# A change to a kernel

A Trainium2 kernel in Tile for eight cores. Each change is traced through the code before it is run; then its result is given, and at the end why.

## The inputs

From the reference program:

~~~python
kernel_name = 'mk_conv_preact_d2_conv_nchw512_e6a6fe'
~~~

The reference program's inputs, by name, type and shape, before any split over the cores:

~~~text
x: bfloat16 [16, 512, 64, 64]
L0_conv_K_w: bfloat16 [49, 512]
L0_conv_K_b: bfloat16 [49]
L0_conv_conv0_w: bfloat16 [512, 512]
L0_conv_conv0_b: bfloat16 [512]
L0_conv_ln_w: bfloat16 [512, 7, 7]
L0_conv_ln_b: bfloat16 [512, 7, 7]
L0_conv_conv1_w: bfloat16 [512, 512]
L0_conv_conv1_b: bfloat16 [512]
L1_conv_WA: bfloat16 [128, 512]
L1_conv_bA: bfloat16 [128]
L1_conv_WB: bfloat16 [128, 512]
L1_conv_bB: bfloat16 [128]
L1_conv_WV: bfloat16 [128, 512]
L1_conv_bV: bfloat16 [128]
L1_conv_WR: bfloat16 [512, 128]
L1_conv_bR: bfloat16 [512]
~~~

## The kernel

This version passes the check below.

~~~python
import numpy as np
from concourse import bass, mybir
from concourse.replica_groups import get_cc_xor_peer_info
F32 = mybir.dt.float32
BF = mybir.dt.bfloat16
ALU = mybir.AluOpType
ACTF = mybir.ActivationFunctionType
AX = mybir.AxisListType
N_CORES = 8
NB = 2
CB = 4
HW = 4096
KK = 49
def input_shard_spec():
    return {"x": (("core_a", "core_b", "hbm"), None, None, None)}
def bc(ap, *shape):
    return ap.to_broadcast(list(shape))
def kernel(tc, ins, outs):
    nc = tc.nc
    out = outs[0].rearrange("b (k p) h w -> b k p (h w)", p=128)
    xin = ins["x"].rearrange("b (k p) h w -> b k p (h w)", p=128)
    eye_np = np.eye(128, dtype=np.float32)
    grp_np = np.kron(np.eye(8), np.ones((16, 16))).astype(np.float32) / 16.0
    m8_np = np.tile(np.eye(8, dtype=np.float32), (16, 1))
    eye_d = nc.inline_tensor(eye_np, name="eyec")
    grp_d = nc.inline_tensor(grp_np, name="grpc")
    m8_d = nc.inline_tensor(m8_np, name="m8c")
    from contextlib import ExitStack
    with ExitStack() as es:
        cst = es.enter_context(tc.sbuf_pool(name="cst", bufs=1))
        big = es.enter_context(tc.sbuf_pool(name="big", bufs=1))
        wrk = es.enter_context(tc.sbuf_pool(name="wrk", bufs=2))
        ps = es.enter_context(tc.psum_pool(name="ps", bufs=1))
        dram = es.enter_context(tc.tile_pool(name="dram", bufs=1, space=bass.MemoryType.DRAM))
        es.enter_context(nc.allow_non_contiguous_dma(reason="small weight loads"))
        ND = 5
        land0 = dram.tile([7, ND, 128, HW // 2], BF, name="land0")
        land1 = [dram.tile([7, 128, HW // 2], BF, name=f"land1{i}") for i in range(3)]
        groups = [list(range(8))]
        def collective(shared, n):
            return tc.collective(replica_groups=groups, shared_outs=shared, sems=n, alternate_barrier_sems=True)
        held = ExitStack()
        es.enter_context(held)
        cc_now = [held.enter_context(collective([land0[:]], ND))]
        def ptile(shape, dt, tag, bufs):
            return ps.tile(shape, dt, name=tag, tag=tag, bufs=bufs)
        eye = cst.tile([128, 128], BF, name="eye")
        eyef = cst.tile([128, 128], F32, name="eyef")
        grp = cst.tile([128, 128], F32, name="grp")
        m8 = cst.tile([128, 8], F32, name="m8")
        grpn = cst.tile([128, 128], F32, name="grpn")
        junk = cst.tile([128, 1024], BF, name="junk")
        zero = cst.tile([128, 1], BF, name="zero")
        nc.vector.memset(zero[:], 0.0)
        onesf = cst.tile([128, 128], F32, name="onesf")
        onesb = cst.tile([128, 128], BF, name="onesb")
        allf = cst.tile([128, 128], F32, name="allf")
        xs_t = [big.tile([128, CB, HW], BF, name=f"x{b}") for b in range(NB)]
        kw_nt = wrk.tile([KK, 512], BF, name="kw_nt", tag="xT", bufs=2)
        nc.sync.dma_start(out=eyef[:], in_=eye_d[:, :])
        nc.sync.dma_start(out=xs_t[0][:, 3, :], in_=xin[0, 3])
        nc.sync.dma_start(out=xs_t[0][:, 0, :], in_=xin[0, 0])
        nc.sync.dma_start(out=grp[:], in_=grp_d[:, :])
        nc.sync.dma_start(out=kw_nt[:], in_=ins["L0_conv_K_w"][:, :])
        nc.sync.dma_start(out=xs_t[0][:, 1, :], in_=xin[0, 1])
        nc.sync.dma_start(out=xs_t[0][:, 2, :], in_=xin[0, 2])
        st_a = big.tile([128, HW], BF, name="st_a", tag="cvn", bufs=2)
        st_b = big.tile([128, 8 * 7 * 64], BF, name="st_b", tag="D", bufs=2)
        kw_n = kw_nt[:]
        w_n = [st_a[:, 2048 * i:2048 * (i + 1)].rearrange("p (o c) -> p o c", c=512) for i in range(2)]
        wabv_n = st_b[:, 512:2048].rearrange("p (i c) -> p i c", c=512)
        wr_n = st_b[:, 2048:2560].rearrange("p (o c) -> p o c", c=128)
        nc.sync.dma_start(out=m8[:], in_=m8_d[:, :])
        for i, wn in enumerate(("L0_conv_conv0_w", "L0_conv_conv1_w")):
            nc.sync.dma_start(out=w_n[i], in_=ins[wn].rearrange("(o p) c -> p o c", p=128))
        def colvec(name):
            t = cst.tile([128, 4], BF, name=name + "_b")
            nc.sync.dma_start(out=t[:], in_=ins[name][:].rearrange("(k p) -> p k", p=128))
            f = cst.tile([128, 4], F32, name=name + "_f")
            nc.vector.tensor_copy(f[:], t[:])
            return f
        b0 = colvec("L0_conv_conv0_b")
        b1 = colvec("L0_conv_conv1_b")
        bR = colvec("L1_conv_bR")
        lnw = cst.tile([128, 4, KK], BF, name="lnw")
        lnb = cst.tile([128, 4, KK], BF, name="lnb")
        nc.sync.dma_start(out=lnw[:], in_=ins["L0_conv_ln_w"].rearrange("(k p) i j -> p k (i j)", p=128))
        nc.sync.dma_start(out=lnb[:], in_=ins["L0_conv_ln_b"].rearrange("(k p) i j -> p k (i j)", p=128))
        babv = cst.tile([1, 384], BF, name="babv")
        for i, n in enumerate(("L1_conv_bA", "L1_conv_bB", "L1_conv_bV")):
            nc.sync.dma_start(out=babv[:, i * 128:(i + 1) * 128], in_=ins[n][:].rearrange("(a m) -> a m", a=1))
        for i, wn in enumerate(("L1_conv_WA", "L1_conv_WB", "L1_conv_WV")):
            nc.sync.dma_start(out=wabv_n[:, i], in_=ins[wn][:, :])
        nc.sync.dma_start(out=wr_n, in_=ins["L1_conv_WR"].rearrange("(o p) c -> p o c", p=128))
        for k in range(CB):
            nc.sync.dma_start(out=xs_t[1][:, k, :], in_=xin[1, k])
        nc.vector.tensor_scalar(grpn[:], grp[:], 1.0 / HW, None, ALU.mult)
        nc.vector.tensor_copy(eye[:], eyef[:])
        nc.vector.memset(onesf[:], 1.0)
        epst = cst.tile([128, 1], F32, name="epst")
        nc.vector.memset(epst[:], 1e-5)
        nc.vector.memset(onesb[:], 1.0)
        nc.vector.memset(allf[:], 1.0 / 128.0)
        def transposed(nat, rows, cols, dst_slice):
            nblk = (cols + 127) // 128
            t = ptile([128, 4, 128], BF, "tp", 2)
            for j in range(nblk):
                nc.tensor.transpose(t[:, j, :rows], nat[:, j * 128:(j + 1) * 128], eye[:rows, :rows])
            nc.scalar.copy(dst_slice, t[:, :nblk, :rows])
        kwT = cst.tile([128, 4, KK], BF, name="kwT")
        w0T = cst.tile([128, 4, 512], BF, name="w0T")
        w1T = cst.tile([128, 4, 512], BF, name="w1T")
        wabvT = cst.tile([128, 4, 384], BF, name="wabvT")
        wrT = cst.tile([128, 512], BF, name="wrT")
        ET = mybir.EngineType
        es.enter_context(tc.manual_schedule(engines={ET.PE, ET.Activation, ET.DVE, ET.SP, ET.Pool}))
        transposed(kw_n, KK, 512, kwT[:])
        def conv_weights():
            for i, dst in enumerate((w0T, w1T)):
                for o in range(4):
                    transposed(w_n[i][:, o], 128, 512, dst[:, :, o * 128:(o + 1) * 128])
        def late_weights():
            for i in range(3):
                transposed(wabv_n[:, i], 128, 512, wabvT[:, :, i * 128:(i + 1) * 128])
            for o in range(4):
                transposed(wr_n[:, o], 128, 128, wrT[:, o * 128:(o + 1) * 128].rearrange("p (a f) -> p a f", a=1))
        def stats_mm(t2, n, gmat):
            pst = ptile([128, 2, n], F32, "tp", 2)
            nc.tensor.matmul(pst[:].rearrange("p a n -> p (a n)"), gmat, t2.rearrange("p a n -> p (a n)"), start=True, stop=True)
            return pst
        def stats_fin(pst, n, m_out, r_out, tagp):
            nc.vector.tensor_copy(m_out, pst[:, 0])
            var = wrk.tile([128, n], F32, name=tagp + "var")
            nc.vector.tensor_tensor(var[:], m_out, m_out, ALU.mult)
            nc.vector.tensor_tensor(var[:], pst[:, 1], var[:], ALU.subtract)
            nc.vector.tensor_scalar(var[:], var[:], 0.0, 1e-5, ALU.max, ALU.add)
            I32 = mybir.dt.int32
            y = wrk.tile([128, n], F32, name=tagp + "y")
            w = wrk.tile([128, n], F32, name=tagp + "w")
            nc.vector.tensor_scalar(y[:].bitcast(I32), var[:].bitcast(I32), 1, None, ALU.arith_shift_right)
            nc.vector.tensor_scalar(y[:].bitcast(I32), y[:].bitcast(I32), -1, 0x5F3759DF, ALU.mult, ALU.add)
            nc.vector.tensor_scalar(var[:], var[:], -0.5, None, ALU.mult)
            for it in range(4):
                nc.vector.tensor_tensor(w[:], y[:], y[:], ALU.mult)
                nc.vector.tensor_tensor(w[:], w[:], var[:], ALU.mult)
                nc.vector.scalar_tensor_tensor(r_out if it == 3 else y[:], w[:], 1.5, y[:], ALU.add, ALU.mult)
        def moments(t2, j, mv):
            nc.vector.tensor_copy(t2[:, 0, j:j + 1], mv[:, 0:1])
            nc.vector.scalar_tensor_tensor(t2[:, 1, j:j + 1], mv[:, 0:1], mv[:, 0:1], mv[:, 1:2], ALU.mult, ALU.add)
        zrow = cst.tile([1, 98], BF, name="zrow")
        nc.vector.memset(zrow[:], 0.0)
        PW = 68
        NR = 9
        PL = NR * PW
        RUN = 8 * PW + 4
        def load(S, k):
            x, m4 = S["x"], S["m4"]
            xp = big.tile([128, 8, NR, PW], BF, name="xp", tag="xp", bufs=2)
            xr = x[:, k, :].rearrange("p (j e w) -> p e j w", e=8, w=64)
            nc.vector.tensor_copy(xp[:, 3:8, 0:8, 4:], xr[:, 0:5])
            nc.vector.tensor_copy(xp[:, 0:3, 1:9, 4:], xr[:, 5:8])
            mk = m4[:, k:k + 1]
            for dst in (xp[:, :, :, 0:4], xp[:, 0:3, 0, 4:], xp[:, 3:8, 8, 4:]):
                zb = bc(zero[:].rearrange("p (a b) -> p a b", a=1) if len(dst.shape) == 3
                        else zero[:].rearrange("p (a b c) -> p a b c", a=1, b=1), *dst.shape)
                nc.vector.tensor_scalar(dst, zb, mk, None, ALU.add)
            xpf = xp[:].rearrange("p a r w -> p (a r w)")
            xs = big.tile([128, 16 * RUN + 8], BF, name="xs", tag="xs", bufs=2)
            def parts(s0, s1):
                for s in range(s0, s1):
                    o0 = (s % 8) * PL + (s // 8) * PW
                    nc.sync.dma_start(out=xs[8 * s:8 * s + 8, :16 * RUN], in_=xpf[:, o0:o0 + RUN])
            return xs, parts
        def taps(S, k, hh):
            GS = S["GS"]
            D = big.tile([128, 8 * 7, 8, 8], BF, name="D", tag="D", bufs=2)
            src = GS[:112, (k * 16 + hh * 8) * 98:(k * 16 + hh * 8 + 8) * 98].rearrange("p (a t) -> p a t", t=14)[:, :, 0:8]
            for c in range(8):
                nc.vector.tensor_scalar(D[:112, :, c, :], src, m8[:112, c:c + 1], None, ALU.mult)
            return D
        def gn1(b, S):
            x = xs_t[b]
            S["t2"] = t2 = wrk.tile([128, 2, CB], F32, name="s1t2")
            if b == 0:
                sa = wrk.tile([128, 2, 4], F32, name="s1sa", bufs=1)
                for i in range(4):
                    for t in range(2):
                        nc.scalar.activation(junk[:], x[:, 3, i * 1024:(i + 1) * 1024], (ACTF.Copy, ACTF.Square)[t],
                                             accum_out=sa[:, t, i:i + 1])
            for k in range(3 if b == 0 else CB):
                st = wrk.tile([128, 8, 6], F32, name="s1st")
                for j in range(8):
                    nc.vector.bn_stats(st[:, j, :], x[:, k, j * 512:(j + 1) * 512])
                    yield
                mv = wrk.tile([128, 2], F32, name="s1mv")
                nc.vector.bn_aggr(mv[:], st[:].rearrange("p a b -> p (a b)"))
                moments(t2, k, mv)
            if b == 0:
                nc.vector.tensor_reduce(t2[:, :, 3], sa[:], AX.X, ALU.add)
                nc.vector.tensor_scalar(t2[:, :, 3], t2[:, :, 3], 1.0 / HW, None, ALU.mult)
        def fill(g, n):
            for _ in range(n):
                next(g, None)
        def front(b, S, more=None):
            x = xs_t[b]
            S["x"] = x
            t2 = S["t2"]
            S["m4"] = m4 = wrk.tile([128, CB], F32, name="m4")
            r4 = wrk.tile([128, CB], F32, name="r4")
            kws = wrk.tile([128, CB, KK], BF, name="kws", bufs=1)
            gt = dram.tile([8 * 64 * 98 + 98], BF, name="gtaps", bufs=2)
            nc.sync.dma_start(out=gt[8 * 64 * 98:].rearrange("(p f) -> p f", p=1), in_=zrow[:])
            G = wrk.tile([128, CB, 7, 14], BF, name="G", bufs=1)
            nc.vector.memset(G[:, :, :, 0:7], 0.0)
            xTs = {}
            def trans(jj):
                tp = ptile([128, 2, 512], BF, "tp", 2)
                for j in range(2):
                    n0 = (jj * 2 + j) * 128
                    for k in range(CB):
                        nc.tensor.transpose(tp[:, j, k * 128:(k + 1) * 128], x[:, k, n0:n0 + 128], eye[:])
                if b == 0:
                    if jj % 8 == 0:
                        xTs["h"] = big.tile([128, 8, 2, 512], BF, name="xTw", tag="xs", bufs=2)
                    xT = xTs["h"][:, jj % 8]
                else:
                    xT = wrk.tile([128, 2, 512], BF, name="xT", tag="xT", bufs=2)[:]
                nc.scalar.copy(xT, tp[:])
                return xT
            if b == 0:
                xT_l = [trans(jj) for jj in range(4)]
            pst = stats_mm(t2[:], CB, grp[:])
            yield 0.5
            stats_fin(pst, CB, m4[:], r4[:], "s1")
            for k in range(CB):
                nc.vector.tensor_scalar(kws[:, k, :], kwT[:, k, :], r4[:, k:k + 1], None, ALU.mult)
            yield 1
            if b == 0:
                xT_l += [trans(jj) for jj in range(4, 8)]
                fill(more, 6)
            L = big.tile([128, 32, KK], F32, name="L", tag="xp", bufs=2)
            for jj in range(4):
                pk = ptile([128, 8, KK], F32, "lg", 3)
                for j in range(8):
                    n0 = (jj * 8 + j) * 128
                    for k in range(CB):
                        nc.tensor.matmul(pk[:, j, :], x[:, k, n0:n0 + 128], kws[:, k, :], start=k == 0, stop=k == 3)
                nc.scalar.copy(L[:, jj * 8:(jj + 1) * 8, :], pk[:])
                yield 0.75
            if b == 0:
                xT_l += [trans(jj) for jj in range(8, 10)]
            m1 = wrk.tile([128, KK], F32, name="m1", bufs=1)
            nc.vector.tensor_reduce(m1[:], L[:].rearrange("p j k -> p k j"), AX.X, ALU.max)
            yield 1.5
            if b == 0:
                xT_l += [trans(jj) for jj in range(10, 14)]
            pm = ptile([KK, 128], F32, "lg", 3)
            nc.tensor.transpose(pm[:], m1[:], eyef[:])
            m49 = wrk.tile([KK, 1], F32, name="m49")
            nc.vector.tensor_reduce(m49[:], pm[:], AX.X, ALU.max)
            dm = wrk.tile([KK, KK], F32, name="dm", bufs=1)
            nc.vector.tensor_scalar(dm[:], eyef[:KK, :KK], m49[:], None, ALU.mult)
            yield 1
            pb = ptile([128, KK], F32, "lg", 3)
            nc.tensor.matmul(pb[:], onesf[:KK, :], dm[:], start=True, stop=True)
            if b == 0:
                xT_l += [trans(jj) for jj in range(14, 16)]
            mb = wrk.tile([128, KK], F32, name="mb", bufs=1)
            nc.vector.tensor_copy(mb[:], pb[:])
            nc.vector.tensor_tensor(L[:], L[:], bc(mb[:].rearrange("p (a k) -> p a k", a=1), 128, 32, KK), ALU.subtract)
            P = wrk.tile([128, 32, KK], BF, name="P", bufs=1)
            nc.scalar.activation(P[:], L[:], ACTF.Exp)
            yield 1.5
            if b == 0:
                conv_weights()
                fill(more, 14)
            else:
                yield None
            tagn = ("lg", 3) if b == 0 else ("cv", 2)
            acc = ptile([128, 5, KK], F32, *(("acc", 1) if b == 0 else tagn))
            xT_n = None if b == 0 else trans(0)
            for jj in range(16):
                xT = xT_l[jj] if b == 0 else xT_n
                if b == 1 and jj < 15:
                    xT_n = trans(jj + 1)
                for j in range(2):
                    jt = jj * 2 + j
                    for k in range(CB):
                        nc.tensor.matmul(acc[:, k, :], xT[:, j, k * 128:(k + 1) * 128], P[:, jt, :],
                                         start=jt == 0 and k == 0, stop=jt == 31, skip_group_check=True)
                    nc.tensor.matmul(acc[:, 4, :], onesb[:], P[:, jt, :], start=False, stop=jt == 31,
                                     skip_group_check=True)
                yield 0.5
            rs = wrk.tile([128, KK], F32, name="rs", bufs=1)
            nc.vector.reciprocal(rs[:], acc[:, 4, :])
            fm = wrk.tile([128, CB, KK], F32, name="fm", bufs=1)
            nc.vector.tensor_tensor(fm[:], acc[:, :4, :], bc(rs[:].rearrange("p (a k) -> p a k", a=1), 128, CB, KK), ALU.mult)
            f = wrk.tile([128, CB, KK], BF, name="f", bufs=1)
            for k in range(CB):
                nc.vector.tensor_scalar(f[:, k, :], fm[:, k, :], m4[:, k:k + 1], r4[:, k:k + 1], ALU.subtract, ALU.mult)
            S["xs0"], parts = load(S, 0)
            parts(0, 14)
            yield 2
            ph = ptile([128, CB, KK], F32, *tagn)
            for o in range(CB):
                for k in range(CB):
                    nc.tensor.matmul(ph[:, o, :], w0T[:, k, o * 128:(o + 1) * 128], f[:, k, :], start=k == 0, stop=k == 3)
            h = wrk.tile([128, CB, KK], F32, name="h", bufs=1)
            nc.vector.tensor_tensor(h[:], ph[:], bc(b0[:].rearrange("p (k a) -> p k a", a=1), 128, CB, KK), ALU.add)
            st = wrk.tile([128, 6], F32, name="lst")
            nc.vector.bn_stats(st[:], h[:].rearrange("p a b -> p (a b)"))
            mv = wrk.tile([128, 2], F32, name="lmv")
            nc.vector.bn_aggr(mv[:], st[:])
            t2 = wrk.tile([128, 2, 1], F32, name="lt2")
            moments(t2, 0, mv)
            yield 2
            g = wrk.tile([128, 1], F32, name="lgm")
            r = wrk.tile([128, 1], F32, name="lgr")
            pst = stats_mm(t2[:], 1, allf[:])
            stats_fin(pst, 1, g[:], r[:], "l")
            nc.vector.tensor_scalar(h[:], h[:], g[:, 0:1], r[:], ALU.subtract, ALU.mult)
            nc.vector.tensor_tensor(h[:], h[:], lnw[:], ALU.mult)
            nc.vector.tensor_tensor(h[:], h[:], lnb[:], ALU.add)
            hr = wrk.tile([128, CB, KK], BF, name="hr", bufs=1)
            nc.vector.tensor_scalar(hr[:], h[:], 0.0, None, ALU.max)
            yield 2.5
            pg = ptile([128, CB, KK], F32, *tagn)
            for o in range(CB):
                for k in range(CB):
                    nc.tensor.matmul(pg[:, o, :], w1T[:, k, o * 128:(o + 1) * 128], hr[:, k, :], start=k == 0, stop=k == 3)
            gf = wrk.tile([128, CB, KK], F32, name="gf", bufs=1)
            nc.vector.tensor_tensor(gf[:], pg[:], bc(b1[:].rearrange("p (k a) -> p k a", a=1), 128, CB, KK), ALU.add)
            for dy in range(7):
                nc.vector.tensor_tensor(G[:, :, :, 13 - dy], gf[:, :, 7 * dy:7 * dy + 7],
                                        bc(r4[:].rearrange("p (k a) -> p k a", a=1), 128, CB, 7), ALU.mult)
            gtv = gt[:8 * 64 * 98].rearrange("(c k g t) -> c k g t", c=8, k=CB, g=16)
            for k in range(CB):
                nc.sync.dma_start(out=gtv[:, k], in_=G[:, k].rearrange("p w t -> p (w t)"))
            S["cy"] = cy = wrk.tile([128, CB], F32, name="cy")
            nc.vector.tensor_reduce(cy[:], G[:].rearrange("p k a w -> p k (a w)"), AX.X, ALU.add)
            nc.vector.scalar_tensor_tensor(cy[:], cy[:], -1.0, m4[:], ALU.mult, ALU.mult)
            if b == 0:
                fill(more, 40)
            yield 2
            S["GS"] = GS = big.tile([128, 64 * 98], BF, name="GS")
            for s in range(14):
                o0 = 13 - s
                (nc.gpsimd if b == 0 and s % 2 else nc.sync).dma_start(
                    out=GS[8 * s:8 * s + 8, :], in_=gt[o0:o0 + 8 * 64 * 98].rearrange("(c f) -> c f", c=8))
            if b == 0:
                late_weights()
            yield 1
        def gn2(S, k0, k1):
            n = k1 - k0
            if k0 == 0:
                S["ws"] = wrk.tile([128, CB, 384], BF, name="ws", bufs=1)
                S["nm"] = wrk.tile([128, CB], BF, name="nm")
            ws, nm = S["ws"], S["nm"]
            t2 = wrk.tile([128, 2, n], F32, name=f"s2t2{n}")
            nc.vector.tensor_reduce(t2[:, 0], S["ysum"][:, k0:k1], AX.X, ALU.add)
            nc.vector.tensor_reduce(t2[:, 1], S["yss"][:, k0:k1], AX.X, ALU.add)
            m = wrk.tile([128, n], F32, name=f"s2m{n}")
            r = wrk.tile([128, n], F32, name=f"s2r{n}")
            pst = stats_mm(t2[:], n, grpn[:])
            stats_fin(pst, n, m[:], r[:], f"s2{n}")
            for k in range(k0, k1):
                nc.vector.tensor_scalar(ws[:, k, :], wabvT[:, k, :], r[:, k - k0:k - k0 + 1], None, ALU.mult)
            nc.vector.tensor_scalar(nm[:, k0:k1], m[:], -1.0, None, ALU.mult)
        def finish_steps(S, k, cvn):
            x, cy, ysum, yss = S["x"], S["cy"], S["ysum"], S["yss"]
            xv = x[:, k, :].rearrange("p (r u w) -> p u r w", u=8, w=64)
            cv = cvn[:].rearrange("p (u r w) -> p u r w", u=8, w=64)
            def square(i):
                for u in (2 * i, 2 * i + 1):
                    nc.scalar.activation(junk[:, :512].rearrange("p (r w) -> p r w", w=64), xv[:, u], ACTF.Square, accum_out=yss[:, k, u:u + 1])
            for i in range(4):
                for u in (2 * i, 2 * i + 1):
                    nc.vector.scalar_tensor_tensor(xv[:, u], cv[:, u], cy[:, k:k + 1], xv[:, u], ALU.add, ALU.add,
                                                   accum_out=ysum[:, k, u:u + 1])
                if i:
                    square(i - 1)
                yield
            square(3)
            if k == 2:
                gn2(S, 0, 3)
        def conv(SS):
            items = [(S, k) for S in SS for k in range(CB)]
            xs_n = SS[0]["xs0"]
            Dn = taps(SS[0], 0, 0)
            fin = iter(())
            yield
            for it, (S, k) in enumerate(items):
                nxt = items[it + 1] if it + 1 < len(items) else None
                xs = xs_n
                cvn = big.tile([128, HW], BF, name="cvn", tag="cvn", bufs=2)
                for G2 in range(8):
                    if G2 % 4 == 0:
                        D = Dn
                    if G2 == 0:
                        Dn = taps(S, k, 1)
                    if G2 == 1 and nxt:
                        xs_n, parts = load(*nxt)
                    if G2 >= 2 and k > 0:
                        next(fin, None)
                    elif G2 in (2, 3):
                        fill(fin, 2 if G2 == 2 else 3)
                    if G2 == 6 and nxt:
                        Dn2 = taps(*nxt, 0)
                    pc = ptile([128, 512], F32, "cv", 2)
                    for w in range(7):
                        for t in range(2):
                            g = 2 * G2 + t
                            st = g * RUN + w + 1
                            nc.tensor.matmul(
                                pc[64 * t:64 * t + 64, :],
                                D[:112, (g % 8) * 7 + w].rearrange("p c u -> p (c u)"),
                                xs[:112, st:st + 8 * PW].rearrange("p (r w) -> p r w", w=PW)[:, :, :64],
                                start=w == 0, stop=w == 6, tile_position=(0, 64 * t), skip_group_check=True)
                    stg = wrk.tile([128, 512], BF, name="stg", bufs=3)
                    nc.scalar.copy(stg[:], pc[:])
                    if 1 <= G2 <= 3 and nxt:
                        parts(5 * G2 - 5, min(5 * G2, 14))
                    for t in range(2):
                        g = 2 * G2 + t
                        (nc.gpsimd if S is SS0 else nc.sync).dma_start(out=cvn[g:128:16, :], in_=stg[64 * t:64 * t + 64, :])
                    if G2 == 7 and nxt:
                        Dn = Dn2
                    yield
                fin = finish_steps(S, k, cvn)
            SS[0]["conv_done"] = True
            for _ in fin:
                yield
        brow = cst.tile([128, 384], BF, name="brow")
        nc.vector.memset(brow[:], 0.0)
        def back(b, S):
            y, ws, nm = S["x"], S["ws"], S["nm"]
            pqs = {}
            def logits(step, k0, k1):
                if k0 == 0:
                    tag, n = ("cv", 2) if b == 1 and step % 5 >= 3 else ("lg", 3)
                    pqs[step] = ptile([128, 3, 128], F32, tag, n)
                pqf = pqs[step][:].rearrange("p a b -> p (a b)")
                for k in range(k0, k1):
                    nc.tensor.matmul(pqf, y[:, k, step * 128:(step + 1) * 128], ws[:, k, :], start=k == 0, stop=False)
            ahead = 5 if b == 1 else 3
            for step in range(ahead):
                logits(step, 0, 3)
            yield 0
            gn2(S, 3, 4)
            yield 1
            def bias_row():
                pbr = ptile([1, 384], F32, "tp", 2)
                for k in range(CB):
                    nc.tensor.matmul(pbr[:], nm[:, k:k + 1], ws[:, k, :], start=k == 0, stop=k == 3)
                nc.vector.tensor_tensor(brow[0:1, :], pbr[:], babv[:], ALU.add)
            yield 0.5
            V = big.tile([128, HW], BF, name="V", tag="xp", bufs=2)
            pgd = ptile([128, 128], F32, "acc", 1)
            st = {}
            vns = {}
            for step in range(35):
                if step < 32:
                    logits(step, 3 if step < ahead else 0, 4)
                    pq = pqs.pop(step)
                    pqf = pq[:].rearrange("p a b -> p (a b)")
                    if step == 0:
                        bias_row()
                    nc.tensor.matmul(pqf, onesb[:], brow[:], start=False, stop=True)
                    nmx = wrk.tile([128, 2], F32, name="nmx", bufs=4)
                    nc.vector.tensor_reduce(nmx[:], pq[:, 1:3, :], AX.X, ALU.max, negate=True)
                    eb = wrk.tile([128, 2, 128], BF, name="eb", bufs=3)
                    sm = wrk.tile([128, 2], F32, name="sm", bufs=4)
                    for t in range(2):
                        nc.scalar.activation(eb[:, t, :], pq[:, 1 + t, :], ACTF.Exp, bias=nmx[:, t:t + 1],
                                             accum_out=sm[:, t:t + 1])
                    st[step] = (pq, eb, sm)
                if 1 <= step <= 32:
                    pq, eb, sm = st[step - 1]
                    j = step - 1
                    if j % 4 == 0:
                        vns[j // 4] = wrk.tile([128, 4, 128], BF, name="vn")
                    rsm = wrk.tile([128, 2], F32, name="rsm", bufs=4)
                    nc.vector.reciprocal(rsm[:], sm[:])
                    a = wrk.tile([128, 128], BF, name="a", bufs=4)
                    if j % 2:
                        nc.scalar.activation(a[:], pq[:, 0, :], ACTF.Copy, scale=rsm[:, 0:1])
                    else:
                        nc.vector.tensor_scalar(a[:], pq[:, 0, :], rsm[:, 0:1], None, ALU.mult)
                    nc.vector.tensor_scalar(vns[j // 4][:, j % 4, :], eb[:, 1, :], rsm[:, 1:2], None, ALU.mult)
                    st[j] = (a, eb)
                if step >= 3:
                    j = step - 3
                    a, eb = st.pop(j)
                    nc.tensor.matmul(pgd[:], a[:], eb[:, 0, :], start=j == 0, stop=j == 31)
                    if j % 4 == 3:
                        tv = ptile([128, 4, 128], BF, "tp", 2)
                        vn = vns.pop(j // 4)
                        for i in range(4):
                            nc.tensor.transpose(tv[:, i, :], vn[:, i, :], eye[:])
                        nc.scalar.copy(V[:, (j // 4) * 512:(j // 4 + 1) * 512], tv[:].rearrange("p a b -> p (a b)"))
                yield 0.12
            gd = wrk.tile([128, 128], BF, name="gd", bufs=1)
            nc.vector.tensor_copy(gd[:], pgd[:])
            pm = ptile([128, 512], F32, "lg", 3)
            nc.tensor.matmul(pm[:], gd[:], wrT[:], start=True, stop=True)
            m2T = wrk.tile([128, 512], BF, name="m2T", bufs=1)
            nc.vector.tensor_copy(m2T[:], pm[:])
            for k in range(CB):
                for j in range(8):
                    tag, n = ("cv", 2) if b == 1 and j % 5 >= 3 else ("lg", 3)
                    po = ptile([128, 512], F32, tag, n)
                    sl = y[:, k, j * 512:(j + 1) * 512]
                    on_act = j % 2 == 1
                    nc.tensor.matmul(po[:], m2T[:, k * 128:(k + 1) * 128], V[:, j * 512:(j + 1) * 512], start=True, stop=not on_act)
                    if on_act:
                        nc.tensor.matmul(po[:], eye[:], sl, start=False, stop=True)
                        nc.scalar.activation(sl, po[:], ACTF.Identity, bias=bR[:, k:k + 1])
                    else:
                        nc.vector.scalar_tensor_tensor(sl, po[:], bR[:, k:k + 1], sl, ALU.add, ALU.add)
                    if b == 1 and k == 0 and j < 4:
                        ship_quarter(j, y)
                    elif j % 4 == 3:
                        ship(b, k, j // 4, y)
                    yield 0.12
        H2 = HW // 2
        CUTS = ((0, 48), (48, 96), (96, 128))
        def piece(i):
            return i // 2, slice((i % 2) * H2, (i % 2 + 1) * H2)
        def increments(arm):
            return sum(bin(get_cc_xor_peer_info(arm.logical + q, q).peer_dma_mask).count("1") for q in range(1, 8))
        def collect(b, i, place, senders=range(1, 8)):
            k, cols = piece(i)
            for q in senders:
                for lo, hi in CUTS:
                    nc.gpsimd.dma_start(out=out[2 * q + b, k][lo:hi, cols], in_=place(q)[lo:hi])
        def send(arm, cc, slot, dst, src):
            pi = get_cc_xor_peer_info(arm.logical, arm.logical % 8)
            cc.remote_dma(dst, src, remote_sem=slot, pid=pi.peer_pid,
                          routing_id=pi.peer_routing_id, dma_engine_mask=pi.peer_dma_mask)
        def in_dram(i):
            return lambda r: land0[r - 1, i]
        def in_x0(r):
            return xs_t[0][:, (r - 1) // 2, ((r - 1) % 2) * H2:((r - 1) % 2 + 1) * H2]
        def arms():
            return tc.SwitchCoreId([mybir.EngineType.Pool], n=128)
        def own(b, i, y):
            k, cols = piece(i)
            nc.gpsimd.dma_start(out=out[b, k][:, cols], in_=y[:, k, cols])
        def ship(b, k, h, y):
            i = 2 * k + h
            cols = piece(i)[1]
            cc = cc_now[0]
            if b == 0:
                place, slot, fresh = in_dram(i), cc.sems[min(i, ND - 1)], i == 0
            else:
                place, slot, fresh = place1[i], cc.sems[i % 4], i == 4
            for arm in arms():
                r = arm.logical % 8
                if r == 0:
                    if b == 0:
                        own(0, i, y)
                    if fresh:
                        cc.wait_entry_barrier(synchronizes=[])
                    if b == 1 or i < ND:
                        cc.wait_inc(slot, increments(arm), acquire=[place(q) for q in range(1, 8)])
                    if b == 1 and i != 3:
                        collect(b, i, place)
                elif b == 1 or i < ND:
                    send(arm, cc, slot, place(r), y[:, k, cols])
            if b == 1 and i == 3:
                held.close()
                cc_now[0] = held.enter_context(collective(shared1, 4))
                for arm in arms():
                    if arm.logical % 8 == 0:
                        collect(1, 3, place1[3])
                        for o in range(4):
                            own(1, o, y)
            if b == 1 and i == 7:
                for arm in arms():
                    if arm.logical % 8 == 0:
                        for o in range(4, 8):
                            own(1, o, y)
        def ship_quarter(s, y):
            cc = cc_now[0]
            cols = slice(512 * s, 512 * (s + 1))
            slot = cc.sems[s and s + 3]
            for arm in arms():
                r = arm.logical % 8
                if r == 0:
                    cc.wait_inc(slot, increments(arm), acquire=[place1[0](q)[:, cols] for q in range(1, 8)])
                    for q in every:
                        nc.gpsimd.dma_start(out=out[2 * q + 1, 0][:, cols], in_=place1[0](q)[:, cols])
                else:
                    send(arm, cc, slot, place1[0](r)[:, cols], y[:, 0, cols])
        def tile_round(cc, i, y):
            k, cols = piece(i)
            for arm in arms():
                r = arm.logical % 8
                if r == 0:
                    cc.wait_entry_barrier(synchronizes=[])
                    cc.wait_inc(cc.sems[-1], increments(arm), acquire=[in_x0(q) for q in range(1, 8)])
                    collect(0, i, in_x0)
                else:
                    send(arm, cc, cc.sems[-1], in_x0(r), y[:, k, cols])
        def on_rank0(*jobs):
            for arm in arms():
                if arm.logical % 8 == 0:
                    for i, senders in jobs:
                        collect(0, i, in_dram(i), senders)
        every = range(1, 8)
        def rest0(y):
            on_rank0((0, every), (1, every))
            held.close()
            for i in (5, 6):
                with collective([y[:]], 1) as cc:
                    on_rank0((i - 3, every))
                    tile_round(cc, i, y)
            on_rank0((4, range(1, 4)))
        def drain(g):
            for _ in g:
                pass
        def weave(main, aux, rate=1.0):
            due = 0.0
            for n in main:
                if n is None:
                    return
                due += n * rate
                while due >= 1.0:
                    next(aux, None)
                    due -= 1.0
        SS = [{}, {}]
        SS0 = SS[0]
        for b in range(NB):
            SS[b]["ysum"] = wrk.tile([128, CB, 8], F32, name="ysum")
            SS[b]["yss"] = wrk.tile([128, CB, 8], F32, name="yss")
        drain(gn1(0, SS[0]))
        g1 = gn1(1, SS[1])
        next(g1)
        drain(front(0, SS[0], g1))
        cs = conv(SS[:1])
        next(cs)
        f1 = front(1, SS[1])
        weave(f1, cs)
        while "conv_done" not in SS[0]:
            next(cs)
        fill(f1, 4)
        for _ in cs:
            fill(f1, 1)
        bk0 = back(0, SS[0])
        for n in (1, 1, 1):
            next(bk0)
            fill(f1, n)
        weave(f1, bk0, 2.5)
        cs = conv(SS[1:])
        next(cs)
        weave(bk0, cs, 1.5)
        rest0(xs_t[0])
        drain(cs)
        xa = [big.tile([128, 4, H2], BF, name=f"la{i}", tag="xs", bufs=2) for i in range(2)]
        ca = [big.tile([128, 2, H2], BF, name=f"lc{i}", tag="cvn", bufs=2) for i in range(2)]
        ga = big.tile([128, 3, H2], BF, name="lg_s", tag="GS")
        def in_xa(r):
            return xa[(r - 1) // 4][:, (r - 1) % 4]
        def in_ca(r):
            return ca[(r - 1) // 2][:, (r - 1) % 2] if r < 5 else ga[:, r - 5]
        def in_land(i):
            return lambda r: land1[i][r - 1]
        place1 = [in_xa, in_ca, in_land(0), in_land(1), in_x0, in_xa, in_land(2), in_ca]
        shared = [xs_t[0][:]] + [t[:] for t in xa + ca + [ga]]
        shared1 = shared + [land1[2][:]]
        cc_now[0] = held.enter_context(collective(shared + [land1[0][:], land1[1][:]], 8))
        on_rank0((4, range(4, 8)))
        tile_round(cc_now[0], 7, xs_t[0])
        drain(back(1, SS[1]))
        held.close()
~~~

## The check

Each version is built for the chip and then run in the instruction-level simulator with its race detector on. The run must end, and the outputs must be finite and agree with the reference within bounds. A version can fail by a data race, a semaphore race, a deadlock, NaN or inf, wrong values, a read of memory that it has not written, or a refusal by the build. The simulator fills memory that was never written with NaN and refuses most reads of bytes that still belong to an earlier tile. Tile gives a tile its slot at its first write; tiles of one tag take their slots in the order in which the code first writes them, while other ready work may be reordered; a deadlock over slots is found when the kernel is built.

## Change 1, to the kernel above

~~~diff
--- before.py
+++ after.py
@@ -35,7 +35,6 @@
         es.enter_context(nc.allow_non_contiguous_dma(reason="small weight loads"))
         ND = 5
         land0 = dram.tile([7, ND, 128, HW // 2], BF, name="land0")
-        land1 = [dram.tile([7, 128, HW // 2], BF, name=f"land1{i}") for i in range(3)]
         groups = [list(range(8))]
         def collective(shared, n):
             return tc.collective(replica_groups=groups, shared_outs=shared, sems=n, alternate_barrier_sems=True)
@@ -517,9 +516,7 @@
                         nc.scalar.activation(sl, po[:], ACTF.Identity, bias=bR[:, k:k + 1])
                     else:
                         nc.vector.scalar_tensor_tensor(sl, po[:], bR[:, k:k + 1], sl, ALU.add, ALU.add)
-                    if b == 1 and k == 0 and j < 4:
-                        ship_quarter(j, y)
-                    elif j % 4 == 3:
+                    if j % 4 == 3:
                         ship(b, k, j // 4, y)
                     yield 0.12
         H2 = HW // 2
@@ -548,60 +545,53 @@
             nc.gpsimd.dma_start(out=out[b, k][:, cols], in_=y[:, k, cols])
         def ship(b, k, h, y):
             i = 2 * k + h
-            cols = piece(i)[1]
+            (ship0, ship1)[b](i, y, y[:, k, piece(i)[1]])
+        def ship0(i, y, src):
             cc = cc_now[0]
-            if b == 0:
-                place, slot, fresh = in_dram(i), cc.sems[min(i, ND - 1)], i == 0
-            else:
-                place, slot, fresh = place1[i], cc.sems[i % 4], i == 4
             for arm in arms():
                 r = arm.logical % 8
                 if r == 0:
-                    if b == 0:
-                        own(0, i, y)
-                    if fresh:
+                    own(0, i, y)
+                    if i == 0:
                         cc.wait_entry_barrier(synchronizes=[])
-                    if b == 1 or i < ND:
-                        cc.wait_inc(slot, increments(arm), acquire=[place(q) for q in range(1, 8)])
-                    if b == 1 and i != 3:
-                        collect(b, i, place)
-                elif b == 1 or i < ND:
-                    send(arm, cc, slot, place(r), y[:, k, cols])
-            if b == 1 and i == 3:
-                held.close()
-                cc_now[0] = held.enter_context(collective(shared1, 4))
-                for arm in arms():
-                    if arm.logical % 8 == 0:
-                        collect(1, 3, place1[3])
-                        for o in range(4):
-                            own(1, o, y)
-            if b == 1 and i == 7:
-                for arm in arms():
-                    if arm.logical % 8 == 0:
-                        for o in range(4, 8):
-                            own(1, o, y)
-        def ship_quarter(s, y):
+                    if i < ND:
+                        cc.wait_inc(cc.sems[i], increments(arm), acquire=[in_dram(i)(q) for q in range(1, 8)])
+                elif i < ND:
+                    send(arm, cc, cc.sems[i], in_dram(i)(r), src)
+        def open_again(arm, cc, i):
+            for q in range(1, 8):
+                pi = get_cc_xor_peer_info(arm.logical, q)
+                cc.remote_sem_update(cc.sems[8], pid=pi.peer_pid, routing_id=pi.peer_routing_id,
+                                     dma_engine_mask=pi.peer_dma_mask & -pi.peer_dma_mask, release=[place1[i](q)])
+        def ship1(i, y, src):
             cc = cc_now[0]
-            cols = slice(512 * s, 512 * (s + 1))
-            slot = cc.sems[s and s + 3]
             for arm in arms():
                 r = arm.logical % 8
                 if r == 0:
-                    cc.wait_inc(slot, increments(arm), acquire=[place1[0](q)[:, cols] for q in range(1, 8)])
-                    for q in every:
-                        nc.gpsimd.dma_start(out=out[2 * q + 1, 0][:, cols], in_=place1[0](q)[:, cols])
+                    if i == 0:
+                        open_again(arm, cc, 2)
+                    cc.wait_inc(cc.sems[i], increments(arm), acquire=[place1[i](q) for q in range(1, 8)])
+                    collect(1, i, place1[i], range(1, 4))
+                    if 1 <= i <= 5:
+                        open_again(arm, cc, i + 2)
+                    collect(1, i, place1[i], range(4, 8))
+                    if i >= 4:
+                        own(1, 2 * i - 8, y)
+                        own(1, 2 * i - 7, y)
                 else:
-                    send(arm, cc, slot, place1[0](r)[:, cols], y[:, 0, cols])
-        def tile_round(cc, i, y):
+                    if i >= 2:
+                        cc.wait_inc(cc.sems[8], 1, block_collective=True)
+                    send(arm, cc, cc.sems[i], place1[i](r), src)
+        def tile_round(cc, i, y, slot=0):
             k, cols = piece(i)
             for arm in arms():
                 r = arm.logical % 8
                 if r == 0:
                     cc.wait_entry_barrier(synchronizes=[])
-                    cc.wait_inc(cc.sems[-1], increments(arm), acquire=[in_x0(q) for q in range(1, 8)])
+                    cc.wait_inc(cc.sems[slot], increments(arm), acquire=[in_x0(q) for q in range(1, 8)])
                     collect(0, i, in_x0)
                 else:
-                    send(arm, cc, cc.sems[-1], in_x0(r), y[:, k, cols])
+                    send(arm, cc, cc.sems[slot], in_x0(r), y[:, k, cols])
         def on_rank0(*jobs):
             for arm in arms():
                 if arm.logical % 8 == 0:
@@ -663,13 +653,10 @@
             return xa[(r - 1) // 4][:, (r - 1) % 4]
         def in_ca(r):
             return ca[(r - 1) // 2][:, (r - 1) % 2] if r < 5 else ga[:, r - 5]
-        def in_land(i):
-            return lambda r: land1[i][r - 1]
-        place1 = [in_xa, in_ca, in_land(0), in_land(1), in_x0, in_xa, in_land(2), in_ca]
+        place1 = [(in_xa, in_ca, in_x0)[i % 3] for i in range(2 * CB)]
         shared = [xs_t[0][:]] + [t[:] for t in xa + ca + [ga]]
-        shared1 = shared + [land1[2][:]]
-        cc_now[0] = held.enter_context(collective(shared + [land1[0][:], land1[1][:]], 8))
+        cc_now[0] = held.enter_context(collective(shared, 10))
         on_rank0((4, range(4, 8)))
-        tile_round(cc_now[0], 7, xs_t[0])
+        tile_round(cc_now[0], 7, xs_t[0], 9)
         drain(back(1, SS[1]))
         held.close()
~~~

### Trace

1. The hunks, in order.
 - `land1` (three DRAM tiles) is removed.
 - In `back`, the `ship_quarter` branch goes. Every half piece now goes through `ship(b, k, j // 4, y)`.
 - `ship` is split into `ship0` (batch 0, `land0`, `cc.sems[i]`) and `ship1` (batch 1). `open_again` is new: remote updates of `cc.sems[8]` from rank 0. `ship_quarter` and the mid-way `held.close()` with a second collective go.
 - `tile_round` takes `slot`, default 0, in place of `sems[-1]`.
 - `place1` becomes a rotation over `in_xa`, `in_ca`, `in_x0`. `shared1` goes, and the last collective has 10 semaphores. The last `tile_round` uses slot 9.

2. Names. `land1`, `in_land` and `shared1` have no remaining reader. `place1` is read in `open_again` and `ship1`, which run only inside `drain(back(1, SS[1]))`, after `place1` is assigned. `every` is still used in `rest0`. Closed.

3. Batch 0. The old code had `cc.sems[min(i, ND - 1)]` guarded by `i < ND`, with `ND = 5`. The new `cc.sems[i]` is read only under `i < ND`, so 0 to 4 of five. `own(0, i, y)` still runs for all eight pieces, and the entry barrier is still waited for at i=0. The behaviour is the same.

4. Slots. In `rest0` the collective has one semaphore, so `sems[0]` is `sems[-1]`. In the last collective slot 9 is `sems[-1]` of 10. Pieces 0 to 7 use 0 to 7 and the opening signal uses 8. No data slot is used twice. Closed.

5. Coverage of the output. For each i, `collect(1, i, place1[i], range(1, 4))` and `range(4, 8)` together cover senders 1 to 7. `own` gives 0,1 at i=4; 2,3 at i=5; 4,5 at i=6; 6,7 at i=7. At i=7 piece 7 of `y` has been written by the loop just before `ship`. Rank 0's own half is complete, and no piece is written twice.

6. Are landing places overwritten before they are collected? `place1` is xa, ca, x0, xa, ca, x0, xa, ca.
 - i=0 on rank 0: `open_again(arm, cc, 2)` with `release=[place1[2](q)]`, that is x0, last read by `collect(0, 7, in_x0)` in `tile_round`. That collect is issued earlier, and the release names those bytes.
 - i=1: opens piece 3 (xa), last read by both collects of piece 0.
 - i=5: opens piece 7 (ca), last read by piece 4.
 In general the opening at i names the place of piece i-1, whose two collects were both issued in the previous `ship1`. The halves 1 to 3 and 4 to 7 of piece i concern a different place. The data side closes on `release=[place1[i](q)]`.

7. First use of xa and ca. Pieces 0 and 1 are sent without an opening, as `if i >= 2` shows. `shared` lists `xa`, `ca` and `ga`, and rank 0 waits for the entry barrier in the last `tile_round`. Piece 0 already went to `in_xa` in the earlier version; piece 1 to `in_ca` is covered by the same list. The shapes agree: `in_xa(r)` and `in_ca(r)` are each [128, 2048], as is `y[:, k, cols]`. Closed.

8. Counts on `sems[8]`. `pi.peer_dma_mask & -pi.peer_dma_mask` leaves one bit. `increments` counts one per mask bit, so by that convention each update adds 1, matching `wait_inc(cc.sems[8], 1, ...)`. Openings are sent for pieces 2 (at i=0) and 3 to 7 (at i=1 to 5): six. A sender waits at i=2 to 7: six. The totals balance.

9. Can it deadlock? A sender at piece 2 needs the opening issued at rank 0's i=0, before rank 0 waits for anything of piece 0. At piece 3 it needs the opening from i=1, which needs only pieces 0 and 1. At piece 7 it needs rank 0's i=5, which needs piece 5, already sent. No cycle.

10. Are two increments of `sems[8]` ever outstanding against one wait? Take peer q.
 - Rank 0, i=0: update A for piece 2.
 - Peer q sends pieces 0 and 1 with no wait on `sems[8]`.
 - Rank 0, i=1: `cc.wait_inc(cc.sems[1], ...)` is met by piece 1, then update B for piece 3 goes out.
 - Peer q, i=2: `cc.wait_inc(cc.sems[8], 1, ...)`.
 Nothing from q between A and B acknowledges A. Piece 1 can be sent whether or not A has arrived, and q can reach its first wait after B was issued. So the first wait, meant for A, has both A and B as candidates.

11. The same at a middle trip. Update C (piece 4) follows rank 0's wait for piece 2, which q sends after its first wait. That wait may have been met by either A or B, and C can be issued before q's second wait. The credit therefore runs one ahead of its consumer through piece 7.

12. Does something order A before B at the semaphore? Both come from rank 0's Pool queue and use the same lowest mask bit for a given q. The Trainium skill's DMA page says a semaphore increment is a strongly ordered write that lands after every earlier write from that engine, which favours A first on silicon if both run on that one engine. It also says two DMAs in flight sharing one semaphore are a hazard, and advises one semaphore per in-flight slot. The code has no wait on A's arrival before B. Whether the race detector accepts engine order for remote updates is not shown.

13. Contrast with the data slots: each is waited for once per collective, with the full sum over seven peers, so no increment can stand in for another. `sems[8]` is the only semaphore with repeated rounds inside one collective, and the removed second collective, opened after the mid-way `held.close()`, was what separated rounds before.

14. Remaining places. `tile_round`'s read of x0 on rank 0 precedes its reopening (step 6). Peers' `xs_t[0]` is the source of `tile_round(…, 7, …)` only locally; remote writes go to rank 0 alone. Dropping `land1` only frees DRAM. The internals of `remote_sem_update` and `block_collective` are not printed.

15. Weighing. Data placement, counts and liveness close. What stays open is step 10: a wait for one opening that the next opening can also meet, with no acknowledgement between them. It is present from piece 2 on. If engine order is honoured the version passes; otherwise a semaphore race on `sems[8]` is reported first. The forecast leans to the semaphore race, with a pass as a serious alternative.

Verdict before the run: it fails with a semaphore race (chance of passing: 42 in 100).

### Result

The version failed with a semaphore race.

~~~text
concourse.bass_interp.WorkerRaceCondition: Worker process crashed during simulation: 2 (exit code 1), 3 (exit code 1), 4 (exit code 1), 5 (exit code 1)
Worker 2 raised bass_rust.SemaphoreRace: core 0 (I-9390) increments semaphore 106:collective_5_88 from 81 to 82 and is ordered neither after Pool (I-41952)'s wait for it >= 81 nor after core 0 (I-8789) (incremented it to 81), which that wait counted: on hardware it may land first and be what that wait saw instead.
(The other workers' errors are in this exception's `raised`, and on stderr.)
~~~

## Trying a fix

Step 10 found it: core 0's I-9390, likely update B, takes semaphore 106 from 81 to 82 unordered after the Pool wait I-41952 and I-8789, likely update A. Consecutive openings need different slots; two suffice, because piece i's data acknowledges its opening before piece i+2's is sent.

~~~diff
--- before.py
+++ after.py
@@ -562,5 +562,5 @@
             for q in range(1, 8):
                 pi = get_cc_xor_peer_info(arm.logical, q)
-                cc.remote_sem_update(cc.sems[8], pid=pi.peer_pid, routing_id=pi.peer_routing_id,
+                cc.remote_sem_update(cc.sems[8 + i % 2], pid=pi.peer_pid, routing_id=pi.peer_routing_id,
                                      dma_engine_mask=pi.peer_dma_mask & -pi.peer_dma_mask, release=[place1[i](q)])
         def ship1(i, y, src):
@@ -581,5 +581,5 @@
                 else:
                     if i >= 2:
-                        cc.wait_inc(cc.sems[8], 1, block_collective=True)
+                        cc.wait_inc(cc.sems[8 + i % 2], 1, block_collective=True)
                     send(arm, cc, cc.sems[i], place1[i](r), src)
         def tile_round(cc, i, y, slot=0):
@@ -656,7 +656,7 @@
         place1 = [(in_xa, in_ca, in_x0)[i % 3] for i in range(2 * CB)]
         shared = [xs_t[0][:]] + [t[:] for t in xa + ca + [ga]]
-        cc_now[0] = held.enter_context(collective(shared, 10))
+        cc_now[0] = held.enter_context(collective(shared, 11))
         on_rank0((4, range(4, 8)))
-        tile_round(cc_now[0], 7, xs_t[0], 9)
+        tile_round(cc_now[0], 7, xs_t[0], 10)
         drain(back(1, SS[1]))
         held.close()
~~~

Openings 2, 4, 6 use slot 8 and 3, 5, 7 use slot 9. A peer sends piece i only after its blocking Pool wait, and rank 0's first collect of piece i holds Pool until all that data is counted, before it opens piece i+2. So each repeated increment follows the earlier wait. One more semaphore is needed. The main risk is a second fault, perhaps in the reused buffers, that this race hid. Chance of passing: 84 in 100.

The patched version passed the check.

The run confirms that alternating `8 + i % 2`, with eleven semaphores and slot 10 for the last `tile_round`, clears the reported race and exposes no second fault; the patched version was not run on a chip. This is a cure: every reuse of an opening slot follows the peer's earlier wait on it. The price is one more semaphore. Which openings the two increments belong to stays a guess, marked "likely". The code shows no other place to mend.

## Why change 1 failed

The deciding rule comes from the message: a later increment that is ordered neither after a wait nor after the increments which that wait counted may be what the wait saw. Before the change no slot carried a second round inside one collective, so no wait had a later round's increment as a candidate.

What a chip would do is not shown: each peer's updates take the same lowest mask bit, and the skill's DMA page lands an engine's semaphore write after its earlier writes. The message says otherwise ("may land first"); no hardware was run.

The trace in hindsight. The forecast was right, and step 10 decided it. Its detail "`cc.wait_inc(cc.sems[1], ...)` is met by piece 1, then update B" is false as mechanism: that call executes nothing. The collects of senders 1 to 3, which read the acquired bytes, wait for the count and precede the update, so the order that the step states holds. Step 11's "rank 0's wait for piece 2" holds when it is read as the wait of those collects.

The counts recount: six openings, six waits, slots 0 to 7 for data. Step 13 names the protection of the data slots rightly.

The failing result settles step 12's doubt: the detector does not accept engine order for these updates. Steps 6 and 7 rested on how `release=` and `shared` work, which is not printed; the patched version keeps both arrangements and passes.

To carry over. When a change adds repeated remote credits on one semaphore inside one collective, check that each next credit is ordered after the receiver's wait for the earlier one, as a reply sent after that wait does, or after the increments which that wait counted. If neither holds, one remedy is to rotate slots until such a reply lies between reuses.
